# A change to a kernel

A Trainium2 kernel in raw Bass. Each change is traced through the code before it is run; then its result is given, and at the end why.

## The inputs

From the reference program:

~~~python
kernel_name = 'mk_flamingo_gated_d1_seqx_r8_5f47f2'
~~~

The reference program's inputs, by name, type and shape:

~~~text
x: float32 [16, 128, 256]
ctx_1024: float32 [16, 128, 128]
fside_BxSx2_0: float32 [16, 128, 2]
g_xattn: float32 [1]
g_ffn: float32 [1]
L0_xattn_Wq: float32 [256, 256]
L0_xattn_Wkv: float32 [128, 512]
L0_xattn_Wout: float32 [256, 256]
L0_xattn_bout: float32 [256]
L0_ffn_Wg: float32 [8, 256, 256]
L0_ffn_Wu: float32 [8, 256, 256]
L0_ffn_Wd: float32 [8, 256, 256]
L0_ffn_Ga: float32 [2, 256, 64]
L0_ffn_Gb: float32 [2, 64, 256]
L0_ffn_Ua: float32 [2, 256, 64]
L0_ffn_Ub: float32 [2, 64, 256]
L0_ffn_Da: float32 [2, 256, 64]
L0_ffn_Db: float32 [2, 64, 256]
L0_ffn_Wr: float32 [256, 8]
L0_ffn_temperature: float32 [1]
~~~

## The kernel

This version passes the check below. Parts that the changes do not touch are left out, as marked.

~~~python
import math
from contextlib import ExitStack
import concourse.bass as bass
from concourse import mybir
F32 = mybir.dt.float32
F32R = mybir.dt.float32r
F16 = mybir.dt.float16
I32 = mybir.dt.int32
ALU = mybir.AluOpType
ACT = mybir.ActivationFunctionType
AX_X = mybir.AxisListType.X
P = 128
def has(b, back):
    return not isinstance(b, int) or b >= back
def i_is(i, n):
    return isinstance(i, int) and i == n
def flamingo_kernel(nc, x, ctxT, pos, g_xattn, g_ffn, Wq, Wkv, Wout, bout, Wexp, GaT, Gb, UaT, Ub, DaT, Db,
                    Wr, temperature, ident, ident16, lower_tri, out):
    B, T, D = x.shape
# ... lines 20 to 49 left out
    with ctx:
# ... lines 51 to 54 left out
        X = sb("X", [P, B, D])
# ... lines 56 to 116 left out
        MV2 = sb("MV2", [P, 2])
        NW2 = sb("NW2", [P, 2])
# ... lines 119 to 122 left out
        H2 = sb("H2", [P, D])
# ... lines 124 to 134 left out
        PS = ctx.enter_context(nc.psum_tensor("PS", [P, 8, 512], F32))
# ... lines 136 to 140 left out
        EXPERT = [*range(NL, NE), *range(NL)]
        TBANK = PS[:, 4, :]
        TB16 = PS[:, 4, :].bitcast(F16)
        YBANK = PS[:, 5, :]
        OBANK = PS[:, 6, :]
        OB16 = PS[:, 6, :].bitcast(F16)
        HBANK = PS[:, 7, :]
        HB16 = PS[:, 7, :].bitcast(F16)
        d_x = [sem(f"d_x{i}") for i in range(4)]
        d_ws = [sem(f"d_ws{i}") for i in range(2)]
        d_ctx = [sem(f"d_ctx{i}") for i in range(2)]
        d_pw = [sem(f"d_pw{i}") for i in range(3)]
        d_gate, d_pos, d_lora, d_const, d_late = [
            sem(n) for n in ("d_gate", "d_pos", "d_lora", "d_const", "d_late")]
        kp_zeroed = sem("kp_zeroed")
        zeroed, tanh_done, inv_temp, tgb_done = sem("zeroed"), sem("tanh_done"), sem("inv_temp"), sem("tgb_done")
        angles, trig, neg_sin = sem("angles"), sem("trig"), sem("neg_sin")
        shift1_done = sem("shift1_done")
        stats1, guess1, rstd1 = sem("stats1"), sem("guess1"), sem("rstd1")
        pw_hi, pw_lo, out_lo = sem("pw_hi"), sem("pw_lo"), sem("out_lo")
        lora_ps, lora_sb, lora_added = sem("lora_ps"), sem("lora_sb"), sem("lora_added")
        wh_done, wl_done = sem("wh_done"), sem("wl_done")
        h_ready, hT_ps, hT_hi, hT_lo, q_ps = sem("h_ready"), sem("hT_ps"), sem("hT_hi"), sem("hT_lo"), sem("q_ps")
        xb_done = sem("xb_done")
        c_hi, c_lo, kv_ps, v_raw, v_done = sem("c_hi"), sem("c_lo"), sem("kv_ps"), sem("v_raw"), sem("v_done")
        k_terms, q_terms = sem("k_terms"), sem("q_terms")
        k_rot, k_hi, k_lo = sem("k_rot"), sem("k_hi"), sem("k_lo")
        q_rot, q_hi, q_lo, m_zero = sem("q_rot"), sem("q_hi"), sem("q_lo"), sem("m_zero")
        kT_ps, kT_sb, qT_ps, qT_sb = sem("kT_ps"), sem("kT_sb"), sem("qT_ps"), sem("qT_sb")
        kp_dma = sem("kp_dma")
        p1_ps, max_done = sem("p1_ps"), sem("max_done")
        qmT_ps, qmT_sb = sem("qmT_ps"), sem("qmT_sb")
        p2_ps, exp_done, av_ps = sem("p2_ps"), sem("exp_done"), sem("av_ps")
        o_sb = sem("o_sb")
        oT_ps, sums_inv, attn, aT_ps = sem("oT_ps"), sem("sums_inv"), sem("attn"), sem("aT_ps")
        a_hi, a_lo, proj_ps, x1_done = sem("a_hi"), sem("a_lo"), sem("proj_ps"), sem("x1_done")
        ln2 = sem("ln2")
        LN2, NEWTON = 4, 2
        newton2 = sem("newton2")
        h2_ready, h2T_ps, h2_hi, h2_lo = sem("h2_ready"), sem("h2T_ps"), sem("h2_hi"), sem("h2_lo")
        rt_ps, rt_sb, rtT_ps, rtT_sb = sem("rt_ps"), sem("rt_sb"), sem("rtT_ps"), sem("rtT_sb")
        r_pool, r_act, r_dve = sem("r_pool"), sem("r_act"), sem("r_dve")
        g_ps, u_ps, silu_done, m_done = sem("g_ps"), sem("u_ps"), sem("silu_done"), sem("m_done")
        CREDIT = 2 * TG
# ... lines 185 to 197 stand in the diff
        @block.sync
        def _(sp):
            xv = x.rearrange("b t d -> t b d")
            sp.dma_start(X[:, 0:4, :], xv[:, 0:4, :]).then_inc(d_x[0], 16)
            sp.dma_start(PW[:, 1, :], Wkv).then_inc(d_pw[1], 16)
            sp.dma_start(CTX[:, 0:CTX0], ctxT[:, 0:CTX0]).then_inc(d_ctx[0], 16)
            sp.dma_start(PW[:, 0, :].rearrange("p (k n) -> p k n", k=DK),
                         Wq.rearrange("(k p) n -> p k n", p=P)).then_inc(d_pw[0], 16)
            sp.dma_start(ID16[:], ident16).then_inc(d_const, 16)
            sp.dma_start(PW[:, 2, :].rearrange("p (k n) -> p k n", k=DK),
                         Wout.rearrange("(k p) n -> p k n", p=P)).then_inc(d_pw[2], 16)
            sp.dma_start(CTX[:, CTX0:], ctxT[:, CTX0:]).then_inc(d_ctx[1], 16)
            sp.dma_start(X[:, 4:8, :], xv[:, 4:8, :]).then_inc(d_x[1], 16)
            sp.dma_start(X[:, 8:12, :], xv[:, 8:12, :]).then_inc(d_x[2], 16)
            sp.dma_start(X[:, 12:16, :], xv[:, 12:16, :]).then_inc(d_x[3], 16)
            sp.dma_start(GATE[:, 0:1], g_xattn.partition_broadcast(P)).then_inc(d_gate, 16)
            sp.dma_start(GATE[:, 1:2], g_ffn.partition_broadcast(P)).then_inc(d_gate, 16)
            sp.dma_start(TEMP[:], temperature.partition_broadcast(P)).then_inc(d_gate, 16)
            sp.dma_start(BOUT[:], bout.partition_broadcast(P)).then_inc(d_late, 16)
            sp.dma_start(TRI[:], lower_tri).then_inc(d_late, 16)
            sp.dma_start(RW[:], Wr.rearrange("(k p) e -> p k e", p=P)).then_inc(d_late, 16)
            for e in range(2):
                sp.dma_start(WS[:, e, :], Wexp[EXPERT[e]]).then_inc(d_ws[e], 16)
            def spread_k(b, par):
                sp.wait_ge(kT_sb, b + 1)
                if has(b, 2):
                    sp.wait_ge(p2_ps, UNITS * (b - 1))
                if isinstance(b, int) and b < 2:
                    sp.wait_ge(kp_zeroed, b + 1)
                for j in range(QUAD):
                    r = slice(j * ROWS, (j + 1) * ROWS)
                    sp.dma_start(KP[r, par, j, :, :].rearrange("p g n -> p (g n)"), KT[r, :]).then_inc(kp_dma, 16)
            def load_low_rank():
                sp.wait_ge(wl_done, 3)
                sp.wait_ge(out_lo, 1)
                for n, (a, c) in enumerate(((GaT, Gb), (UaT, Ub), (DaT, Db))):
                    sp.dma_start(LORA_A[:, n], a.rearrange("l r f -> r l f")).then_inc(d_lora, 16)
                    sp.dma_start(LORA_B[:, n], c.rearrange("l r f -> r l f")).then_inc(d_lora, 16)
            def step(i, par):
                if live(i + 2):
                    spread_k(i + 2, par)
                if i_is(i, B - 3):
                    load_low_rank()
            pipeline(sp, step)
# ... lines 242 to 246 left out
            for g in range(NG):
                for h in range(HALVES):
                    tiles = slice(TG * g + 2 * h, TG * g + 2 * (h + 1))
                    sp.wait_ge(acc_done, CREDIT + TG * NG * (NE - 1) + tiles.stop)
                    sp.dma_start(ov[:, tiles, :], X[:, tiles, :]).then_inc(d_out, 16)
            sp.wait_ge(d_out, 16 * NG * HALVES)
        @block.gpsimd
        def _(pool):
            nc.gpsimd.memset(EPSC[:], EPS)
            nc.gpsimd.memset(NHALF[:], -0.5)
            nc.gpsimd.memset(ZERO[:], 0.0)
            nc.gpsimd.memset(KS[:], 0.0).then_inc(zeroed, 1)
            nc.gpsimd.memset(QS[:], 0.0).then_inc(zeroed, 1)
            nc.gpsimd.memset(VA[:], 0.0).then_inc(zeroed, 1)
            pool.wait_ge(zeroed, 3)
            nc.gpsimd.memset(KS[:, :, 24], -1.0).then_inc(zeroed, 1)
            nc.gpsimd.memset(VA[:, :, :, 16], 1.0)
            nc.gpsimd.memset(VA[:, :, :, 49], 1.0).then_inc(zeroed, 1)
            def project_low(n):
                pool.wait_ge(pw_hi, n + 1)
                if n == 3:
                    nc.gpsimd.tensor_tensor(RWL[:], RW[:], RWH[:].bitcast(F32), ALU.subtract).then_inc(out_lo, 1)
                else:
                    nc.gpsimd.tensor_tensor(PWL[:, 2, :], PW[:, 2, :], PWH[:, 2, :].bitcast(F32),
                                            ALU.subtract).then_inc(out_lo, 1)
            def c_low(b):
                pool.wait_ge(c_hi, b + 1)
                if has(b, 1):
                    pool.wait_ge(kv_ps, b)
                nc.gpsimd.tensor_tensor(CL[:], CTX[:, bass.ds(b * P, P)], CH[:].bitcast(F32),
                                        ALU.subtract).then_inc(c_lo, 1)
            def add_bias(b):
                pool.wait_ge(h_ready, b + 1)
                pool.wait_ge(tgb_done, 1)
                nc.gpsimd.tensor_tensor(X[:, bass.ds(b, 1), :], X[:, bass.ds(b, 1), :],
                                        TGB[:, :].rearrange("p (o d) -> p o d", o=1), ALU.add).then_inc(xb_done, 1)
            def rotate(b, terms, ta, tb, rot, hi, lo, done):
                pool.wait_ge(terms, 3 * (b + 1))
                if has(b, 1):
                    pool.wait_ge(hi, b)
                    pool.wait_ge(lo, b)
                nc.gpsimd.tensor_tensor(rot[:], ta[:], tb[:], ALU.add).then_inc(done, 1)
            def low16(b, rot, S, at, hi, lo):
                pool.wait_ge(hi, b + 1)
                r = rot[:].rearrange("p (h d) -> p h d", d=HD)
                nc.gpsimd.tensor_tensor(S[:, :, at:at + HD], r, S[:, :, 0:HD], ALU.subtract).then_inc(lo, 1)
            def clear_max(b, par):
                if has(b, 2):
                    pool.wait_ge(qmT_ps, 2 * (b - 1))
                else:
                    pool.wait_ge(zeroed, 2)
                nc.gpsimd.tensor_tensor(QS[:, par, :, 24], KS[:, :, 25], KS[:, :, 25], ALU.add).then_inc(m_zero, 1)
            def rstd2_of(b):
                pool.wait_ge(ln2, LN2 * (b + 1))
# ... lines 301 to 306 stand in the diff
                    pool.wait_ge(av_ps, AV * (b - 1))
                zero = KS[:, 0:16, 25:26].unsqueeze(2).to_broadcast([P, 16, 2, HD])
                nc.gpsimd.tensor_tensor(VA[:, par].rearrange("p n (s c) -> p n s c", s=2)[:, :, :, 0:HD],
                                        VRAW.rearrange("p (n s c) -> p n s c", s=2, c=HD), zero,
                                        ALU.add).then_inc(v_done, 1)
            def front(b, par):
                rotate(b, k_terms, KA, KB, KR, k_hi, k_lo, k_rot)
                low16(b, KR, KS, HD, k_hi, k_lo)
                rotate(b, q_terms, QA, QB, QR, q_hi, q_lo, q_rot)
                clear_max(b, par)
                low16(b, QR, QS[:, par], 2 * HD, q_hi, q_lo)
                if live(b + 1):
                    c_low(b + 1)
                v_place(b, par)
                if has(b, 2):
                    add_bias(b)
            def rstd1_of(part):
                r = PARTS[part]
                pool.wait_ge(guess1, part + 1)
                nc.gpsimd.tensor_tensor(RS1[:, r], NW1[:, r], NHALF[:].to_broadcast([P, r.stop - r.start]),
                                        ALU.pow).then_inc(rstd1, 1)
            def low_third(e, n):
                c = slice(512 * n, 512 * (n + 1))
                pool.wait_ge(wh_done, 3 * e + n + 1)
                nc.gpsimd.tensor_tensor(WL[:, e, c], WS[:, e, c], WH[:, e, c].bitcast(F32),
                                        ALU.subtract).then_inc(wl_done, 1)
            def add_low_rank(e, n):
                k = 3 * EXPERT[e] + n
                c = slice(512 * n, 512 * (n + 1))
                pool.wait_ge(lora_sb, k + 1)
                nc.gpsimd.tensor_tensor(WS[:, e % 2, c], WS[:, e % 2, c], DELTA[:, k, :],
                                        ALU.add).then_inc(lora_added, 1)
                pool.wait_ge(lora_added, k + 1)
            def split_expert(e, slot):
                for n in range(3):
                    c = slice(512 * n, 512 * (n + 1))
                    if EXPERT[e] < NL:
                        add_low_rank(e, n)
                    nc.gpsimd.tensor_scalar(WH[:, slot, c], WS[:, slot, c], 1.0, None, ALU.mult).then_inc(wh_done, 1)
                    pool.wait_ge(wh_done, 3 * e + n + 1)
                    nc.gpsimd.tensor_tensor(WL[:, slot, c], WS[:, slot, c], WH[:, slot, c].bitcast(F32),
                                            ALU.subtract).then_inc(wl_done, 1)
            def step(i, par):
                if i_is(i, -2):
                    rstd1_of(0)
                    c_low(0)
                if live(i + 2):
                    front(i + 2, par)
                if i_is(i, -2):
                    project_low(2)
                if i_is(i, 0):
                    rstd1_of(1)
                if i_is(i, -1):
                    project_low(3)
                    pool.wait_ge(tanh_done, 1)
                    nc.gpsimd.tensor_scalar(TGB[:], BOUT[:], TG2[:, 0:1], None, ALU.mult).then_inc(tgb_done, 1)
                    add_bias(0)
# ... lines 364 to 369 stand in the diff
                cnt = [rp]
                s = slice(lo, hi)
                n = hi - lo
                def did(ins):
                    cnt[0] += 1
                    ins.then_inc(r_pool, 1)
                    pool.wait_ge(r_pool, cnt[0])
                th, sig, dist, zone, tmp, e1, e3, w = [RT[:, k, s, :] for k in range(8)]
                gt, eq = RC[:, 0, s], RC[:, 1, s]
                diff = gt
                wsum, none, some, fsum = [RV[:, k, s] for k in range(4)]
                def wide(v):
                    return v.unsqueeze(2).to_broadcast([P, n, NE])
                if rp == 0:
                    pool.wait_ge(c_lo, B)
                pool.wait_ge(r_act, ra + 1)
                did(nc.gpsimd.tensor_scalar(sig, th, 0.5, 0.5, ALU.mult, ALU.add))
                did(nc.gpsimd.tensor_scalar(zone, sig, LOWER, None, ALU.is_ge))
                did(nc.gpsimd.tensor_scalar(tmp, sig, UPPER, None, ALU.is_le))
                did(nc.gpsimd.tensor_tensor(zone, zone, tmp, ALU.mult))
                did(nc.gpsimd.tensor_scalar(sig, sig, CENTER, None, ALU.subtract))
                assert cnt[0] == rp + 5
                pool.wait_ge(r_act, ra + 2)
                mine = dist.unsqueeze(3).to_broadcast([P, n, NE, NE])
                other = dist.unsqueeze(2).to_broadcast([P, n, NE, NE])
# ... lines 395 to 400 stand in the diff
                did(nc.gpsimd.tensor_tensor(gt, gt, eq, ALU.add))
                pool.wait_ge(r_dve, rd + 1)
                did(nc.gpsimd.tensor_scalar(tmp, tmp, 1.5, None, ALU.is_lt))
                pool.wait_ge(r_act, ra + 4)
                did(nc.gpsimd.tensor_tensor(e3, e3, tmp, ALU.mult))
                did(nc.gpsimd.tensor_tensor(w, e1, zone, ALU.mult))
                pool.wait_ge(r_dve, rd + 5)
                did(nc.gpsimd.tensor_tensor(e3, e3, wide(fsum), ALU.mult))
                did(nc.gpsimd.tensor_scalar(none, wsum, 1e-8, None, ALU.is_lt))
                did(nc.gpsimd.tensor_scalar(some, none, -1.0, 1.0, ALU.mult, ALU.add))
                did(nc.gpsimd.tensor_tensor(e3, e3, wide(none), ALU.mult))
                did(nc.gpsimd.tensor_tensor(w, w, wide(some), ALU.mult))
                did(nc.gpsimd.tensor_tensor(w, w, e3, ALU.add))
                pool.wait_ge(r_dve, rd + 8)
                did(nc.gpsimd.tensor_scalar(tmp, w, TG2[:, 1:2], None, ALU.mult))
                did(nc.gpsimd.tensor_tensor(WT[:, s, :], tmp, wide(wsum), ALU.mult))
                assert cnt[0] == rp + 21
            pipeline(pool, step)
            router(0, B - TG, 0, 0, 0, between=B - 1)
            low_third(1, 2)
            router(B - TG, B, 21, 4, 8)
            for e in range(2, NE):
                pool.wait_ge(d_ws[e % 2], 16 * (e // 2 + 1))
                pool.wait_ge(d_ps, HALVES * NG * (e - 1))
                split_expert(e, e % 2)
        @block.scalar
        def _(act):
            act.dma_start(POS[:], pos.rearrange("b t c -> t b c")).then_inc(d_pos, 16)
            act.dma_start(ID[:], ident).then_inc(d_const, 16)
            def project_high(n):
                if n == 3:
                    act.wait_ge(d_late, 48)
                    nc.scalar.activation(RWH[:], RW[:], ACT.Copy).then_inc(pw_hi, 1)
                else:
                    act.wait_ge(d_pw[PW_ORDER[n]], 16)
                    nc.scalar.activation(PWH[:, PW_ORDER[n], :], PW[:, PW_ORDER[n], :], ACT.Copy).then_inc(pw_hi, 1)
            def clear_kp(par):
                act.wait_ge(zeroed, 1)
                nc.scalar.activation(KP[:, par].rearrange("p j g n -> p (j g n)").bitcast(F32),
                                     ZERO[:].to_broadcast([P, QUAD * GROUPS * P // 2]), ACT.Copy).then_inc(kp_zeroed, 1)
            def c_high(b):
                if has(b, 1):
                    act.wait_ge(kv_ps, b)
                    act.wait_ge(c_lo, b)
# ... lines 445 to 448 left out
                nc.scalar.activation(CH[:], CTX[:, bass.ds(b * P, P)], ACT.Copy).then_inc(c_hi, 1)
            def norm1(b):
                act.wait_ge(shift1_done, 1 if isinstance(b, int) and b < PARTS[1].start else 2)
                if has(b, 1):
                    act.wait_ge(hT_ps, b)
                nc.scalar.activation(H[:].unsqueeze(1), X[:, bass.ds(b, 1), :], ACT.Identity,
                                     bias=NB1[:, bass.ds(b, 1)], scale=RS1[:, bass.ds(b, 1)]).then_inc(h_ready, 1)
            def hT_high(b):
                act.wait_ge(hT_ps, b + 1)
                if has(b, 1):
# ... lines 459 to 461 left out
            def v_evac(b):
                act.wait_ge(k_terms, 3 * (b + 1))
                if has(b, 1):
                    act.wait_ge(v_done, b)
                nc.scalar.activation(VRAW, TBANK[:, D:2 * D], ACT.Copy).then_inc(v_raw, 1)
            def k_evac(b):
                act.wait_ge(kT_ps, b + 1)
                if has(b, 1):
                    act.wait_ge(kp_dma, 16 * QUAD * b)
                nc.scalar.activation(KT[:], TB16, ACT.Copy).then_inc(kT_sb, 1)
            def q_evac(b, par):
                act.wait_ge(qT_ps, b + 1)
                if has(b, 2):
                    act.wait_ge(p1_ps, UNITS * (b - 1))
                nc.scalar.activation(QTA[par].rearrange("p g n -> p (g n)"), HB16, ACT.Copy).then_inc(qT_sb, 1)
            def qm_evac(b, half):
                act.wait_ge(qmT_ps, 2 * b + half + 1)
                if has(b, 1):
                    act.wait_ge(p2_ps, UNITS * (b - 1) + 4 * (half + 1))
                s = slice(GROUPS // 2 * half, GROUPS // 2 * (half + 1))
                nc.scalar.activation(QTB[:, s, :].rearrange("p g n -> p (g n)"),
                                     [TB16, OB16][half][:, 512 * half:512 * (half + 1)],
                                     ACT.Copy).then_inc(qmT_sb, 1)
            def exps(b, u):
                act.wait_ge(p2_ps, UNITS * b + u + 1)
                if has(b, 1) or u >= 4:
                    act.wait_ge(av_ps, AV * b + u // 2 - 1)
                nc.scalar.activation(E[:, u % 4, :], LT[u % 2], ACT.Exp, scale=SCALE).then_inc(exp_done, 1)
            def o_evac(b):
                act.wait_ge(av_ps, AV * (b + 1))
                if has(b, 1):
                    act.wait_ge(oT_ps, b)
                nc.scalar.activation(OS[:], OBANK, ACT.Copy).then_inc(o_sb, 1)
            def a_high(b):
                act.wait_ge(aT_ps, b + 1)
                if has(b, 1):
# ... lines 498 to 500 left out
            def h2_high(b):
                act.wait_ge(h2T_ps, b + 1)
                nc.scalar.activation(H2H[:, :, bass.ds(b * P, P)],
                                     YBANK[:, 0:D].rearrange("p (k n) -> p k n", k=DK), ACT.Copy).then_inc(h2_hi, 1)
            def step(i, par):
                a, f, b, t, w = i + 2, i + 1, i, i - 1, i - 2
                A, Fr, Bk, Tl, Wl = [live(n) for n in (a, f, b, t, w)]
# ... lines 508 to 554 left out
                if Wl:
# ... lines 556 to 576 left out
            pipeline(act, step)
            def silu(n, c):
                act.wait_ge(g_ps, FK * n + c + 1)
                if has(n, 1):
                    act.wait_ge(m_done, FK * (n - 1) + c + 1)
                nc.scalar.activation(SIL[:, c, :], PS[:, c, :], ACT.Silu).then_inc(silu_done, 1)
            def mid_high(n, c, par):
                act.wait_ge(m_done, FK * n + c + 1)
                if has(n, 2):
# ... lines 586 to 619 left out
            with act.Fori(4, NE * NG, 2) as n:
                n = act.snap(n)
# ... lines 622 to 624 left out
        def _(dve):
            def stats1_of(b):
                if b % 4 == 0:
                    dve.wait_ge(d_x[b // 4], 16)
                nc.vector.bn_stats(ST1[:, b, :], X[:, b, :]).then_inc(stats1, 1)
# ... lines 630 to 641 left out
            for n in range(2):
                nc.vector.tensor_scalar(ANG[:, 0, :, n], posv, FREQ[n], None, ALU.mult).then_inc(angles, 1)
# ... lines 644 to 647 left out
            nc.vector.tensor_scalar(TURN[:], flat, 1.0 / TWO_PI, ROUND, ALU.mult, ALU.add).then_inc(angles, 1)
            dve.wait_ge(angles, 4)
            nc.vector.tensor_scalar(TURN[:], TURN[:], ROUND, None, ALU.subtract).then_inc(angles, 1)
            dve.wait_ge(angles, 5)
            nc.vector.scalar_tensor_tensor(flat, TURN[:], -PI2_HI, flat, ALU.mult, ALU.add).then_inc(angles, 1)
            dve.wait_ge(angles, 6)
            nc.vector.scalar_tensor_tensor(flat, TURN[:], -PI2_LO, flat, ALU.mult, ALU.add).then_inc(angles, 1)
            dve.wait_ge(angles, 7)
            nc.vector.tensor_scalar(flat, flat, 3.1415925, -3.1415925, ALU.min, ALU.max).then_inc(angles, 1)
            def project_low(n):
                w = PW_ORDER[n]
                dve.wait_ge(pw_hi, n + 1)
                nc.vector.tensor_tensor(PWL[:, w, :], PW[:, w, :], PWH[:, w, :].bitcast(F32),
                                        ALU.subtract).then_inc(pw_lo, 1)
            def shift1(part):
                dve.wait_ge(rstd1, part + 1)
                r = PARTS[part]
                nc.vector.scalar_tensor_tensor(NB1[:, r], MV1[:, r, 0], -1.0, RS1[:, r],
                                               ALU.mult, ALU.mult).then_inc(shift1_done, 1)
            def hT_low(b):
                dve.wait_ge(hT_hi, b + 1)
                if has(b, 1):
                    dve.wait_ge(q_ps, b)
                nc.vector.tensor_tensor(HTL[:], HBANK[:, 0:D], HTH[:].bitcast(F32), ALU.subtract).then_inc(hT_lo, 1)
            def rope(b, bank, ready, ta, tb, rot, terms):
                dve.wait_ge(ready, b + 1)
                if has(b, 1):
# ... lines 675 to 678 left out
                sin, cos, nsin = [TRIG[:, k, bass.ds(b, 1), :] for k in range(3)]
                nc.vector.tensor_tensor(da, src, cos.unsqueeze(3).to_broadcast([P, HEADS, 4, 2]),
                                        ALU.mult).then_inc(terms, 1)
                nc.vector.tensor_tensor(db[:, :, :, 0], src[:, :, :, 1], nsin.to_broadcast([P, HEADS, 4]),
                                        ALU.mult).then_inc(terms, 1)
                nc.vector.tensor_tensor(db[:, :, :, 1], src[:, :, :, 0], sin.to_broadcast([P, HEADS, 4]),
                                        ALU.mult).then_inc(terms, 1)
            def high16(b, rot, S, gap, done, hi, free, back, per):
                dve.wait_ge(done, b + 1)
                if has(b, back):
                    dve.wait_ge(free, per * (b - back + 1))
                else:
                    dve.wait_ge(zeroed, 4)
                src = rot[:].rearrange("p (h d) -> p h d", d=HD).unsqueeze(2).to_broadcast([P, HEADS, 2, HD])
                dst = S[:, :, 0:2 * gap].rearrange("p h (r d) -> p h r d", r=2)[:, :, :, 0:HD]
                nc.vector.tensor_copy(dst, src).then_inc(hi, 1)
            def row_max(b, u, par):
                dve.wait_ge(p1_ps, UNITS * b + u + 1)
                if u == 0:
                    dve.wait_ge(qT_ps, b + 1)
                nc.vector.tensor_reduce(QS[:, par, UH * u:UH * (u + 1), 24],
                                        LM[u % 2].rearrange("p (h n) -> p h n", h=UH),
                                        AX_X, ALU.max).then_inc(max_done, 1)
            def divide(b):
                dve.wait_ge(oT_ps, b + 1)
                o = YBANK.rearrange("p (n c) -> p n c", c=ROWS)
                if has(b, 1):
                    dve.wait_ge(attn, b)
                nc.vector.reciprocal(RSUM[:], o[:, :, 16:18]).then_inc(sums_inv, 1)
                dve.wait_ge(sums_inv, b + 1)
                if has(b, 1):
                    dve.wait_ge(aT_ps, b)
                nc.vector.tensor_tensor(AT[:].rearrange("p (n s c) -> p n s c", s=2, c=HD),
                                        o[:, :, 0:16].rearrange("p n (s c) -> p n s c", s=2),
                                        RSUM[:].unsqueeze(3).to_broadcast([P, HEADS // 2, 2, HD]),
                                        ALU.mult).then_inc(attn, 1)
            def a_low(b):
                dve.wait_ge(a_hi, b + 1)
                nc.vector.tensor_tensor(ATL[:], YBANK[:, 0:D], ATH[:].bitcast(F32), ALU.subtract).then_inc(a_lo, 1)
            def residual(b):
                dve.wait_ge(proj_ps, b + 1)
                dve.wait_ge(xb_done, b + 1)
                nc.vector.scalar_tensor_tensor(X[:, bass.ds(b, 1), :], YBANK[:, 0:D].unsqueeze(1), TG2[:, 0:1],
                                               X[:, bass.ds(b, 1), :], ALU.mult, ALU.add).then_inc(x1_done, 1)
            def stats2(b):
                dve.wait_ge(x1_done, b + 1)
                if has(b, 1):
                    dve.wait_ge(ln2, LN2 * b)
                nc.vector.memset(TICK[:], 0.0).then_inc(ln2, 1)
                nc.vector.bn_stats(ST2[:].unsqueeze(1), X[:, bass.ds(b, 1), :]).then_inc(ln2, 1)
            def variance2(b):
                dve.wait_ge(ln2, LN2 * b + 2)
                if has(b, 1):
# ... lines 732 to 743 stand in the diff
                nc.vector.tensor_tensor(H2L[part], YBANK[:, 0:D].rearrange("p (k n) -> p k n", k=DK),
                                        H2H[part].bitcast(F32), ALU.subtract).then_inc(h2_lo, 1)
            def logits_evac(g):
                dve.wait_ge(rt_ps, g + 1)
                if g:
                    dve.wait_ge(rtT_ps, g)
                else:
                    dve.wait_ge(kp_dma, 16 * QUAD * B)
                nc.vector.tensor_copy(RTS[:], RT_BANKS[g][0][0:NE, :]).then_inc(rt_sb, 1)
            def logits_place(g):
                dve.wait_ge(rtT_ps, g + 1)
                nc.vector.tensor_copy(LG[:, TG * g:TG * (g + 1), :].rearrange("p b e -> p (b e)"),
                                      RT_BANKS[g][1][:, 0:TG * NE]).then_inc(rtT_sb, 1)
            def step(i, par):
                a, f, t, w = i + 2, i + 1, i - 1, i - 2
                A, Fr, Tl, Wl = [live(n) for n in (a, f, t, w)]
                start, final = i_is(i, -2) or i_is(i, -1), i_is(i, B - 1)
                def row(u):
                    if Fr:
                        row_max(f, u, 1 - par)
                if i_is(i, -2):
                    project_low(0)
                    shift1(0)
                    project_low(1)
                    dve.wait_ge(trig, 1)
                    nc.vector.tensor_scalar(TRIG[:, 2], TRIG[:, 0], -1.0, None, ALU.mult).then_inc(neg_sin, 1)
                    dve.wait_ge(neg_sin, 1)
                if start:
                    hT_low(a)
                if A:
                    rope(a, TBANK[:, 0:D], kv_ps, KA, KB, k_rot, k_terms)
                if start:
                    high16(a, KR, KS, 2 * HD, k_rot, k_hi, kT_ps, 1, 1)
                if Tl:
                    divide(t)
                if final:
                    logits_evac(0)
                if A and not start:
                    hT_low(a)
                row(0)
# ... lines 784 to 791 stand in the diff
                    rope(a, HBANK[:, D:2 * D], q_ps, QA, QB, q_rot, q_terms)
                row(2)
                if final:
                    logits_place(0)
                if Tl:
                    a_low(t)
                if final:
                    logits_evac(1)
                    logits_place(1)
                row(3)
                if A:
                    high16(a, QR, QS[:, par], HD, q_rot, q_hi, qmT_ps, 2, 2)
                row(4)
                if Tl:
                    residual(t)
                row(5)
                if Tl:
                    stats2(t)
                row(6)
                if Tl:
                    variance2(t)
                if final:
                    logits_evac(2)
                if Wl:
                    h2_low(w)
                row(7)
                if final:
                    logits_place(2)
                if i_is(i, -2):
                    for n in range(PARTS[1].start, 3 * B // 4):
                        stats1_of(n)
                if i_is(i, -1):
                    for n in range(3 * B // 4, B):
                        stats1_of(n)
                    guess1_of(1)
                    dve.wait_ge(d_gate, 48)
                    nc.vector.reciprocal(HIT[:, 0:1], TEMP[:]).then_inc(inv_temp, 1)
                    dve.wait_ge(inv_temp, 1)
                    nc.vector.tensor_scalar(HIT[:, 1:2], HIT[:, 0:1], 0.5, None, ALU.mult).then_inc(inv_temp, 1)
            def router_ranks(lo, hi, rp):
                s = slice(lo, hi)
                dve.wait_ge(r_pool, rp + 10)
                nc.vector.tensor_reduce(RT[:, 4, s, :], RC[:, 0, s], AX_X, ALU.add).then_inc(r_dve, 1)
            def router_sums(lo, hi, rp, rd):
                s = slice(lo, hi)
# ... lines 837 to 839 left out
                nc.vector.tensor_reduce(raw, e3, AX_X, ALU.add).then_inc(r_dve, 1)
                dve.wait_ge(r_dve, rd + 3)
                nc.vector.tensor_scalar(raw, raw, 1e-8, None, ALU.max).then_inc(r_dve, 1)
                dve.wait_ge(r_dve, rd + 4)
                nc.vector.reciprocal(fsum, raw).then_inc(r_dve, 1)
            def router_total(lo, hi, rp, rd):
                s = slice(lo, hi)
                w, wsum, raw = RT[:, 7, s, :], RV[:, 0, s], RV[:, 4, s]
                dve.wait_ge(r_pool, rp + 19)
                dve.wait_ge(r_dve, rd + 5)
                nc.vector.tensor_reduce(raw, w, AX_X, ALU.add).then_inc(r_dve, 1)
                dve.wait_ge(r_dve, rd + 6)
                nc.vector.tensor_scalar(raw, raw, 1e-8, None, ALU.max).then_inc(r_dve, 1)
                dve.wait_ge(r_dve, rd + 7)
                nc.vector.reciprocal(wsum, raw).then_inc(r_dve, 1)
            pipeline(dve, step)
            def mid_product(n, c):
                dve.wait_ge(silu_done, FK * n + c + 1)
                dve.wait_ge(u_ps, FK * n + c + 1)
                if has(n, 1):
                    dve.wait_ge(mh_done, FK * (n - 1) + c + 1)
                    dve.wait_ge(ml_done, FK * (n - 1) + c + 1)
                nc.vector.tensor_tensor(MID[:, c, :], SIL[:, c, :], PS[:, 2 + c, :], ALU.mult).then_inc(m_done, 1)
            def mid_low(n, c, par):
                dve.wait_ge(mh_done, FK * n + c + 1)
                if has(n, 2):
                    dve.wait_ge(d_ps, HALVES * (n - 1))
                nc.vector.tensor_tensor(ML[:, par, c, :], MID[:, c, :], MH[:, par, c, :].bitcast(F32),
                                        ALU.subtract).then_inc(ml_done, 1)
            def mid(n, par):
                for c in range(FK):
                    mid_product(n, c)
                for c in range(FK):
                    mid_low(n, c, par)
            def accumulate(n, e, g, par):
                if has(n, NG):
                    dve.wait_ge(acc_done, CREDIT + TG * (n - NG + 1))
                else:
                    dve.wait_ge(r_pool, 42 if g == NG - 1 else 21)
                for k in range(TG):
                    if k % 2 == 0:
                        dve.wait_ge(d_ps, HALVES * n + k // 2 + 1)
                    tile = TG * g + k
                    o = PS[:, OUT_BANK[par]:OUT_BANK[par] + 2, :].rearrange("p a (c d) -> p (a c) d", c=2)[:, k, :]
# ... lines 884 to 890 stand in the diff
            variance2(B - 1)
            mid_product(0, 0)
# ... lines 893 to 899 stand in the diff
            mid_product(1, 1)
            logits_evac(NG - 1)
            logits_place(NG - 1)
            router_ranks(0, B - TG, 0)
            mid_low(1, 0, 1)
            mid_low(1, 1, 1)
            router_sums(0, B - TG, 0, 0)
            router_total(0, B - TG, 0, 0)
            accumulate(0, EXPERT[0], 0, 0)
            mid(2, 0)
            accumulate(1, EXPERT[0], 1, 1)
            mid(3, 1)
            accumulate(2, EXPERT[0], 2, 0)
            router_ranks(B - TG, B, 21)
            mid(4, 0)
            router_sums(B - TG, B, 21, 8)
            router_total(B - TG, B, 21, 8)
            accumulate(3, EXPERT[0], 3, 1)
            with dve.Fori(1, NE - NL, 1) as e:
                e = dve.snap(e)
                for g in range(NG):
                    mid(e * NG + (g + 1), (g + 1) % 2)
                    accumulate(e * NG + g, e + NL, g, g % 2)
            for n in range(NG * (NE - NL), NG * NE):
                if n < NG * NE - 1:
                    mid(n + 1, (n + 1) % 2)
                accumulate(n, EXPERT[n // NG], n % NG, n % 2)
        @block.tensor
        def _(pe):
            mm = nc.tensor.matmul
            def low_rank(k):
                e, n = divmod(k, 3)
                if k == 0:
                    pe.wait_ge(d_lora, 16 * 6)
                if k >= 2:
                    pe.wait_ge(lora_sb, k - 1)
                for j in range(DK):
                    last = mm(PS[:, LORA_BANK[k % 2], F * j:F * (j + 1)], LORA_A[:, n, e, P * j:P * (j + 1)],
                              LORA_B[:, n, e, :], start=True, stop=True)
                last.then_inc(lora_ps, 1)
            def product(dst, pairs):
                last = None
                ops = []
                for (sh, sl), (mh, ml) in pairs:
# ... lines 944 to 947 left out
            def transpose_h(b):
                pe.wait_ge(h_ready, b + 1)
                if has(b, 1):
# ... lines 951 to 956 left out
            def project_kv(b):
                pe.wait_ge(c_lo, b + 1)
                if has(b, 2):
                    pe.wait_ge(qmT_sb, 2 * (b - 2) + 1)
                elif has(b, 1):
# ... lines 962 to 965 left out
            def project_q(b):
                pe.wait_ge(hT_lo, b + 1)
                if not has(b, 1):
# ... lines 969 to 987 left out
            def logits(b, u, par):
# ... lines 989 to 991 left out
                if has(b, 1) or u >= 2:
# ... lines 993 to 995 left out
            def transpose_qm(b, half, par):
                pe.wait_ge(max_done, UNITS * b + 4 * (half + 1))
                if half:
                    if has(b, 1):
# ... lines 1000 to 1002 left out
                        pe.wait_ge(kT_sb, b + 2)
                transpose16(QS[:, par], GROUPS // 2 * half, GROUPS // 2 * (half + 1), qmT_ps, [TB16, OB16][half])
            def logits_t(b, u, par):
                if u % 4 == 0:
                    pe.wait_ge(qmT_sb, 2 * b + u // 4 + 1)
                if has(b, 1) or u >= 2:
                    pe.wait_ge(exp_done, UNITS * b + u - 1)
                for j in range(QUAD):
                    last = mm(LT[u % 2][:, P * j:P * (j + 1)], KP[:, par, j, u, :], QTB[:, u, :],
                              start=True, stop=True)
                last.then_inc(p2_ps, 1)
            def attend(b, u, par):
                pe.wait_ge(exp_done, UNITS * b + 2 * (u + 1))
                if u == 0:
                    pe.wait_ge(v_done, b + 1)
                    pe.wait_ge(qmT_sb, 2 * (b + 1))
                for s in range(2):
                    for c in range(4):
                        pair = 4 * u + c
                        last = mm(OBANK[32 * c:32 * (c + 1), P * u:P * (u + 1)],
                                  VA[:, par, pair, 32 * s:32 * (s + 1)],
                                  E[:, 2 * (u % 2) + c // 2, P * (2 * (c % 2) + s):P * (2 * (c % 2) + s + 1)],
                                  start=s == 0, stop=s == 1)
                last.then_inc(av_ps, 1)
            def transpose_o(b):
                pe.wait_ge(o_sb, b + 1)
                if has(b, 2):
                    pe.wait_ge(h2_lo, b - 1)
                for r in range(4):
                    last = nc.tensor.transpose(YBANK[:, P * r:P * (r + 1)], OS[:, P * r:P * (r + 1)], ID[:])
                last.then_inc(oT_ps, 1)
            def transpose_a(b):
                pe.wait_ge(attn, b + 1)
                for k in range(DK):
                    last = nc.tensor.transpose(YBANK[:, P * k:P * (k + 1)], AT[:, P * k:P * (k + 1)], ID[:])
                last.then_inc(aT_ps, 1)
            def project_o(b):
                pe.wait_ge(a_lo, b + 1)
                if not has(b, 1):
                    pe.wait_ge(out_lo, 1)
                product(YBANK[:, 0:D],
                        [((ATH[:, P * k:P * (k + 1)], ATL[:, P * k:P * (k + 1)]),
                          (PWH[:, 2, D * k:D * (k + 1)], PWL[:, 2, D * k:D * (k + 1)]))
                         for k in range(DK)]).then_inc(proj_ps, 1)
            def transpose_h2(b):
# ... lines 1048 to 1053 stand in the diff
            def router_logits(g):
                pe.wait_ge(h2_lo, TG * (g + 1))
                if g:
                    pe.wait_ge(rt_sb, g)
                else:
                    pe.wait_ge(max_done, UNITS * B)
                    pe.wait_ge(out_lo, 2)
                s = slice(GT * g, GT * (g + 1))
                product(RT_BANKS[g][0][0:NE, :], [((RWH[:, k, :], RWL[:, k, :]), (H2H[:, k, s], H2L[:, k, s]))
                                                  for k in range(DK)]).then_inc(rt_ps, 1)
            def router_transpose(g):
                pe.wait_ge(rt_sb, g + 1)
                if g == NG - 1:
                    pe.wait_ge(qmT_sb, 2 * B)
                elif g:
                    pe.wait_ge(rtT_sb, g)
                for k in range(TG):
                    last = nc.tensor.transpose(RT_BANKS[g][1][:, NE * k:NE * (k + 1)], RTS[:, P * k:P * (k + 1)],
                                               ID[0:NE, 0:NE])
                last.then_inc(rtT_ps, 1)
            def step(i, par):
                a, f, b, t, w = i + 2, i + 1, i, i - 1, i - 2
                A, Fr, Bk, Tl, Wl = [live(n) for n in (a, f, b, t, w)]
                start, final = i_is(i, -2) or i_is(i, -1), i_is(i, B - 1)
                def lt(u):
                    if Bk:
                        logits_t(b, u, par)
                def lm(u):
                    if Fr:
                        logits(f, u, 1 - par)
                def av(u):
                    if Bk:
                        attend(b, u, par)
                lt(0)
                if start:
                    transpose_h(a)
                if A:
                    project_kv(a)
                if Tl:
                    transpose_o(t)
                if Bk:
                    transpose_qm(b, 1, par)
                lt(1)
                if i_is(i, -1):
# ... lines 1098 to 1136 left out
                if Wl:
# ... lines 1138 to 1144 left out
            pipeline(pe, step)
            def gate_up_columns(n, g, slot, c):
                for part, base, done in ((0, 0, g_ps), (1, 2, u_ps)):
                    if has(n, 1):
# ... lines 1149 to 1215 left out
            with pe.Fori(2, NE - 2, 2) as e:
                e = pe.snap(e)
# ... lines 1218 to 1254 left out
~~~

## The check

Each version is built for the chip and then run in the instruction-level simulator with its race detector on. The run must end, and the outputs must be finite and agree with the reference within bounds. A version can fail by a data race, a semaphore race, a deadlock, NaN or inf, wrong values, a read of memory that it has not written, or a refusal by the build. The simulator fills memory that was never written with NaN and refuses most reads of bytes that still belong to an earlier tile.

## Change 1, to the kernel above

~~~diff
--- before.py
+++ after.py
@@ -185,13 +185,7 @@
         mh_done, ml_done, d_ps, acc_done, d_out = sem("mh_done"), sem("ml_done"), sem("d_ps"), sem("acc_done"), sem("d_out")
         block = ctx.enter_context(nc.Block())
         def pipeline(eng, step):
-            for i in (-2, -1, 0, 1, 2):
-                step(i, i % 2)
-            with eng.Fori(0, (B - 6) // 2) as half:
-                i = eng.snap(2 * half + 3)
-                step(i, 1)
-                step(i + 1, 0)
-            for i in range(B - 3, B):
+            for i in range(-2, B):
                 step(i, i % 2)
         def live(b):
             return not isinstance(b, int) or 0 <= b < B
@@ -301,6 +295,12 @@
                 nc.gpsimd.tensor_tensor(NW2[:, 0:1], MV2[:, 1:2], EPSC[:], ALU.add).then_inc(newton2, 1)
                 pool.wait_ge(newton2, NEWTON * b + 1)
                 nc.gpsimd.tensor_tensor(NW2[:, 1:2], NW2[:, 0:1], NHALF[:], ALU.pow).then_inc(newton2, 1)
+            def norm2(b):
+                pool.wait_ge(newton2, NEWTON * (b + 1))
+                if has(b, 1):
+                    pool.wait_ge(h2T_ps, b)
+                nc.gpsimd.tensor_scalar(H2[:].unsqueeze(1), X[:, bass.ds(b, 1), :], MV2[:, 0:1], NW2[:, 1:2],
+                                        ALU.subtract, ALU.mult).then_inc(h2_ready, 1)
             def v_place(b, par):
                 pool.wait_ge(v_raw, b + 1)
                 if has(b, 2):
@@ -364,6 +364,7 @@
                     add_bias(1)
                 if live(i - 1):
                     rstd2_of(i - 1)
+                    norm2(i - 1)
                 if isinstance(i, int) and i in SPLIT_STEPS[:-1]:
                     low_third(*divmod(SPLIT_STEPS.index(i), 3))
             def router(lo, hi, rp, ra, rd, between=None):
@@ -395,6 +396,7 @@
                 did(nc.gpsimd.tensor_tensor(diff, mine, other, ALU.subtract))
                 if between is not None:
                     rstd2_of(between)
+                    norm2(between)
                 did(nc.gpsimd.tensor_scalar(eq, diff, 0.0, None, ALU.is_equal))
                 did(nc.gpsimd.tensor_scalar(gt, diff, 0.0, None, ALU.is_gt))
                 did(nc.gpsimd.tensor_tensor(eq, eq, TRI[:].unsqueeze(1).to_broadcast([P, n, NE, NE]), ALU.mult))
@@ -732,12 +734,6 @@
                     dve.wait_ge(h2_ready, b)
                 nc.vector.memset(TICK[:], 0.0).then_inc(ln2, 1)
                 nc.vector.bn_aggr(MV2[:], ST2[:]).then_inc(ln2, 1)
-            def norm2(b):
-                dve.wait_ge(newton2, NEWTON * (b + 1))
-                if has(b, 1):
-                    dve.wait_ge(h2T_ps, b)
-                nc.vector.tensor_scalar(H2[:].unsqueeze(1), X[:, bass.ds(b, 1), :], MV2[:, 0:1], NW2[:, 1:2],
-                                        ALU.subtract, ALU.mult).then_inc(h2_ready, 1)
             def h2_low(b):
                 dve.wait_ge(h2_hi, b + 1)
                 part = (slice(None), slice(None), bass.ds(b * P, P))
@@ -784,8 +780,6 @@
                 if i_is(i, 1):
                     shift1(1)
                 row(1)
-                if Wl:
-                    norm2(w)
                 if A:
                     if not start:
                         high16(a, KR, KS, 2 * HD, k_rot, k_hi, kT_ps, 1, 1)
@@ -884,7 +878,6 @@
                     nc.vector.scalar_tensor_tensor(X[:, tile, :], o, WT[:, tile, bass.ds(e, 1)], X[:, tile, :],
                                                    ALU.mult, ALU.add).then_inc(acc_done, 1)
             divide(B - 1)
-            norm2(B - 2)
             a_low(B - 1)
             residual(B - 1)
             stats2(B - 1)
@@ -893,7 +886,6 @@
             h2_low(B - 2)
             mid_product(0, 1)
             mid_low(0, 0, 0)
-            norm2(B - 1)
             mid_low(0, 1, 0)
             h2_low(B - 1)
             mid_product(1, 0)
@@ -1048,6 +1040,8 @@
                 pe.wait_ge(h2_ready, b + 1)
                 if live(b + 1):
                     pe.wait_ge(x1_done, b + 2)
+                if has(b, 1):
+                    pe.wait_ge(h2_lo, b)
                 for k in range(DK):
                     last = nc.tensor.transpose(YBANK[:, P * k:P * (k + 1)], H2[:, P * k:P * (k + 1)], ID[:])
                 last.then_inc(h2T_ps, 1)
~~~

### Trace

1. Hunks in order.
   - `pipeline`: the peeled steps and `Fori` become `for i in range(-2, B)` on every engine.
   - Pool gains `norm2(b)`: waits `newton2` and `h2T_ps`, reads X, MV2 and NW2, writes H2, increments `h2_ready`.
   - Pool `step` calls `norm2(i - 1)` after `rstd2_of(i - 1)`; `router` calls `norm2(between)`.
   - Vector loses the `norm2` definition and its calls: `norm2(w)` in `step`, and `norm2(B - 2)` and `norm2(B - 1)` in the tail.
   - `transpose_h2` gains `pe.wait_ge(h2_lo, b)` when b ≥ 1.

2. Unrolling. `d_x` has four groups of four tiles, so B = 16. The old order was -2..2, then half = 0..4 giving i = 3..12, then 13..15. The new range gives the same 18 steps. Parity: i = 3 gave par 1, and 3 % 2 = 1; i = -1 gives 1 in Python. For i = 3..12 the values i-2..i+2 run 1..14, all live.

3. Does any test change meaning when i is an integer? At i = 3, t is 2 and w is 1, so `has(1, 2)` could differ from the old always-true result. Printed uses on w: `h2_low(w)` has no such test; `transpose_h2` uses back 1, and w = 1 satisfies it. For t = 2, back 1 and 2 both hold. The test `isinstance(b, int) and b < PARTS[1].start` in `norm1` selects 1 only for tiles below that start; these lie in part 0, whose NB1 slice the first `shift1` writes. `SPLIT_STEPS[:-1]` could match a middle i. Six thirds for experts 0 and 1 are needed, the last printed as `low_third(1, 2)`; the passing code could only run the other five at peeled steps, so no middle value can be required there. The hidden lines, 445-448 among them, are not decided here.

4. Operands of the Pool `norm2`. All are SBUF tensors: H2 is `sb("H2", [P, D])`, MV2 and NW2 are `[P, 2]`. Pool already runs `tensor_scalar(TGB[:], BOUT[:], TG2[:, 0:1], ...)` with a pointer scalar and X through `bass.ds(b, 1)`. The two scalars come from tensors handled as F32 by the same instruction before. The Trainium skill forbids Pool PSUM, which is not involved. The shape stays [P, 1, D], the operations (x - mean) * rstd.

5. Data into `norm2(b)`. `rstd2_of` waits `ln2` at 4(b + 1), after `bn_aggr` wrote MV2, and increments `newton2` twice; `norm2` waits 2(b + 1), so even the same-engine read of NW2 is fenced. For b = 0: ln2 ≥ 4, newton2 ≥ 2. For b = 7: 32 and 16. For b = 15: 64 and 32. X[b] is final because `stats2` waits `x1_done` at b + 1 before the `bn_stats` that precedes that count.

6. Overwrites of the inputs. Can the Vector engine replace MV2 while Pool still reads it? `variance2(b)` has `dve.wait_ge(h2_ready, b)` before its `bn_aggr`. For b = 1 it needs one completed `norm2`, namely tile 0. The next NW2 write waits for that `bn_aggr`, hence also for the previous `norm2`. Closed in both directions.

7. H2 and `h2_ready`. `norm2(b)` waits `h2T_ps` at b, so transposes of tile b-1 have finished with H2. `h2_ready` now has one incrementing engine, Pool: steps i = 1..15 give tiles 0..14 and `between=B - 1` gives tile 15, 16 in total. The second `router` call passes no `between`. No Vector increment remains.

8. What order did the removed Vector calls carry? Formerly `h2_ready` at b + 1 implied that the Vector queue had passed `h2_low(b - 1)`, which reads YBANK. With Pool signalling, that implication goes: `transpose_h2(b)` could overwrite YBANK during that read. The new `pe.wait_ge(h2_lo, b)` counts precisely `h2_low(0..b-1)`. Since `h2_low` waits `h2_hi`, ScalarE's read of the same bank is also finished. `residual(b + 1)` is covered by `x1_done` at b + 2; for tile 15 there is no later residual, and `residual(15)` precedes `ln2` 64, hence `h2_ready` 16.

9. Other implications for tile 15: the old call also followed `mid_product(0, 0)`, `mid_product(0, 1)` and `mid_low(0, 0, 0)`. These have their own `m_done` and `ml_done` increments, and the printed SIL consumer on ScalarE waits on `m_done`; PE tail lines are left out. The Vector engine's lost `h2T_ps` wait is regained where it matters, as `h2_low` waits `h2_hi`, and `h2_high` waits `h2T_ps`.

10. Deadlock in the steady loop, step 8. Pool: `front(10)`, `rstd2_of(7)`, then `norm2(7)` waiting `h2T_ps` ≥ 7, meaning `transpose_h2(6)`. That needs `h2_ready` ≥ 7 (`norm2(6)`, Pool step 7), `x1_done` ≥ 8 (`residual(7)`, Vector step 8) and `h2_lo` ≥ 6 (`h2_low(5)`, Vector step 7). Vector step 8 reaches `residual(7)` using `a_lo`, `proj_ps` and rows, whose Pool inputs came from `front(10)` or earlier. `variance2(7)` needs `h2_ready` ≥ 7, again from Pool step 7. Pool's next front, for tile 11, is used in step 9. No edge goes back.

11. First trips: step 1 runs `norm2(0)` without an `h2T_ps` wait. Step 2 runs `norm2(1)` needing `transpose_h2(0)`, which needs `residual(1)` in Vector step 2 and no `h2_lo` wait. `variance2(1)` needs `norm2(0)`, already possible.

12. Tail. Pool step 15 runs `norm2(14)`, needing `transpose_h2(13)`. Then `router` stops at `norm2(15)` with r_pool at 6, needing `ln2` 64 and `h2T_ps` 15. `transpose_h2(14)` needs `norm2(14)`, `residual(15)` and `h2_lo` 14, none depending on later router work. Could Vector block on the router first? `router_ranks` waits r_pool 10, but stands after `h2_low(B - 1)`. `accumulate` is later still. PE work before `transpose_h2(14)` cannot require mid results beyond `mid_product(0, 0)`, as Vector's `h2_low(14)` already stood in front of the rest. The chain then goes `variance2(15)`, `rstd2_of(15)`, `norm2(15)`, `transpose_h2(15)`, `h2_low(15)`.

13. Later X writes: `accumulate` waits `d_ps`, downstream of the expert matmuls, which consume transposed H2; thus Pool's X reads precede them. The riskiest new access is the YBANK write in `transpose_h2`, closed by `h2_lo`. The remaining uncertainty is hidden lines under unrolling. The forecast is a pass.

Verdict before the run: it passes the check (chance of passing: 88 in 100).

### Result

The version passed the check. It also gave the right result on a Trainium2 chip.

## Why change 1 passed

A near version failed with a data race:

~~~text
PsumBankConflict: PSUM bank conflict (core 0): PE WRITE(PS) and the earlier DVE READ(PS) both use PSUM bank 5, partitions 0-31, and nothing orders them: the earlier instruction is DVE instruction #471 and engine PE is only synchronized with DVE instructions through #470.
Prior Instruction I-2164 : DVE TensorTensor wait:S[h2_hi]>=15 out=[dt.float32r@H2L_set+1792:[[4096, 128], [2048, 2], [1, 128]]] in=[dt.float32@PS_set+2560:[[4096, 128], [1, 256]], dt.float32@H2H_set+1792:[[4096, 128], [2048, 2], [1, 128]]] op=AluOpType.subtract  update:S[h2_lo]++1
[cut]
~~~

From that version to this one:

~~~diff
--- before.py
+++ after.py
@@ -186,11 +186,5 @@
         block = ctx.enter_context(nc.Block())
         def pipeline(eng, step):
-            for i in (-2, -1, 0, 1, 2):
-                step(i, i % 2)
-            with eng.Fori(0, (B - 6) // 2) as half:
-                i = eng.snap(2 * half + 3)
-                step(i, 1)
-                step(i + 1, 0)
-            for i in range(B - 3, B):
+            for i in range(-2, B):
                 step(i, i % 2)
         def live(b):
@@ -1047,4 +1041,6 @@
                 if live(b + 1):
                     pe.wait_ge(x1_done, b + 2)
+                if has(b, 1):
+                    pe.wait_ge(h2_lo, b)
                 for k in range(DK):
                     last = nc.tensor.transpose(YBANK[:, P * k:P * (k + 1)], H2[:, P * k:P * (k + 1)], ID[:])
~~~

The easiest place to break is the write of `YBANK` (`PS[:, 5, :]`, bank 5) by `transpose_h2(15)`. When `norm2` sat in Vector's queue, `norm2(B - 1)` stood after `h2_low(B - 2)`, so `h2_ready` at 16 also meant that Vector's read of bank 5 was over. Pool now raises `h2_ready` and carries no such order. For b up to 14 the wait `pe.wait_ge(x1_done, b + 2)` still covers it, since `residual(b + 1)` follows `h2_low(b - 1)` in Vector's queue. At b = 15 `live(b + 1)` is false and that wait disappears. `residual(15)` and `variance2(15)`, which lead to `h2_ready` 16, stand before `h2_low(14)`.

The near version lacks `pe.wait_ge(h2_lo, b)`. Its message names a Vector subtract with `h2_hi` at 15 and `H2L` offset 1792 = 14 * 128, hence `h2_low(14)`, with PE ordered only through the instruction before it. The PE instruction is cut; likely it is `transpose_h2(15)`. Here that transpose waits for `h2_lo` 15, which `h2_low(14)` raises. The message states the rule: two engines must not use one bank unordered. The Trainium skill's PSUM page agrees, by bank and quadrant.

The trace in hindsight. The forecast was right. Step 8 decided it: it saw the lost order and closed it with `h2_lo`. One claim there is false: "`transpose_h2(b)` could overwrite YBANK during that read", said of every b. For b = 1 to 14, `x1_done` at b + 2 comes from `residual(b + 1)`, which Vector runs after `h2_low(b - 1)`; only b = 15 was exposed. Step 9 also errs in calling ScalarE the SIL consumer: `silu` writes SIL and Vector's `mid_product` reads it, and the `m_done` wait guards that overwrite. The counts in steps 5, 7, 10, 11 and 12 hold on recount. Steps 3, 9 and 12 partly rested on left-out lines; the run found no deadlock or race in them, which settles that doubt for this version. The pass on the chip is reported separately.

To carry over. When a producer moves to another engine, list what its semaphore also implied through the old queue's order, and check the last tile, where a guard such as `live(b + 1)` drops another wait that covered the same bank.
